# A change to a kernel

A Trainium2 kernel in raw Bass. Each change is traced through the code before it is run; then its result is given, and at the end why.

## The kernel

This version passes the check below. Parts that the changes do not touch are left out, as marked.

~~~python
from contextlib import ExitStack
import concourse.bass as bass
from concourse import mybir
import numpy as np
STAGES = (0, 1, 2, 3, 4, 5, 6, 7)
ALU = mybir.AluOpType
ACT = mybir.ActivationFunctionType
AX = mybir.AxisListType
F32 = mybir.dt.float32
F32R = mybir.dt.float32r
BF16 = mybir.dt.bfloat16
U32 = mybir.dt.uint32
P = 128
B, S, D = 4, 512, 128
TPC = S // P
NT = B * TPC
T = B * S
H8, HD8 = 16, 8
LN_EPS = 1e-5
NEG = -1.0e30
def tiles(c, n=TPC):
    return bass.ds(c * n, n)
# ... lines 23 to 28 stand in the diff
    def did(self, ins):
        self.n += 1
        ins.then_inc(self.sem, 1)
        return self.n
    def wait(self, n=None):
        self.eng.wait_ge(self.sem, self.base + (self.n if n is None else n))
    def then(self, ins):
        self.did(ins)
        self.wait()
    def end(self):
        assert self.n == self.total, (self.sem, self.n, self.total)
class Shared:
    def __init__(self, nc, ctx, weights, extra):
        self.nc, self.weights, self.extra = nc, weights, extra
        self.x = ctx.enter_context(nc.sbuf_tensor("x_resid", [P, NT, D], F32))
        self.xnT = ctx.enter_context(nc.sbuf_tensor("xnT", [P, T], F32))
        self.ident = ctx.enter_context(nc.sbuf_tensor("ident", [P, P], F32))
        self.identb = ctx.enter_context(nc.sbuf_tensor("identb", [P, P], BF16))
        self.mhalf = ctx.enter_context(nc.sbuf_tensor("mhalf", [P, NT], F32))
        self.sems, self.old_sems, self.fresh, self.stale = ExitStack(), ExitStack(), [], []
        order = list(weights.values())
# ... lines 50 to 55 stand in the diff
            self.outs = nc.dram_tensor("expert_rows", [2 * T + SLOTS7, D], F32, kind="Internal").ap()
    def sem(self, name):
        s = self.sems.enter_context(self.nc.semaphore(name))
        self.fresh.append(s)
        return s
    def stage_over(self):
        self.old_sems.close()
        self.old_sems, self.sems = self.sems, ExitStack()
        self.stale, self.fresh = self.fresh, []
    def w(self, stage):
        buf = self.wbuf[list(self.weights).index(stage) % 2]
        out, at = {}, 0
        for name, rows, n in self.weights[stage][1]:
            out[name] = buf[0:rows, at:at + n]
            at += n
        return out
    def spare(self, ctx, name, stage, n):
        order = list(self.weights)
        at = order.index(stage) + 1
# ... lines 75 to 78 left out
        return ctx.enter_context(self.nc.sbuf_tensor(name, [P, n], F32))[:, :]
    def gen(self, w):
        out, at = {}, 0
# ... lines 82 to 89 left out
    def load_next(self, eng, stage):
        for s in self.stale:
            eng.sem_clear(s)
        order = list(self.weights)
        at = order.index(stage) + 1
        if at < len(order):
            self.load_weights(eng, order[at])
class LayerNorm:
    def __init__(self, sh, ctx, tag, ps=None, src=None, keep=None, affine=None, split=False):
# ... lines 99 to 103 left out
        self.sh, self.ps, self.keep, self.affine = sh, ps, keep, affine
        self.src = sh.x if src is None else src
        sb = lambda n, shape: ctx.enter_context(nc.sbuf_tensor(f"{tag}_{n}", shape, F32))
        sem = lambda n: sh.sem(f"{tag}_{n}")
# ... lines 108 to 110 left out
        self.xn = keep if keep is not None else sb("ln_xn", [P, 2, TPC, D])
        self.s_stats, self.s_mv = sem("ln_stats_done"), sem("ln_moments_done")
        self.s_eps, self.s_rstd = sem("ln_eps_added"), sem("ln_rstd_done")
        self.s_xn, self.s_T, self.ready = sem("ln_scaled"), sem("ln_transposed"), sem("xnT_ready")
# ... lines 115 to 133 left out
    def stats_of(self, dve, c):
        nc = self.sh.nc
        for t in range(c * TPC, (c + 1) * TPC):
            nc.vector.bn_stats(self.stats[:, t, :], self.src[:, t, :]).then_inc(self.s_stats, 1)
        for t in range(c * TPC, (c + 1) * TPC):
            dve.wait_ge(self.s_stats, t + 1)
            nc.vector.bn_aggr(self.mv[:, t, :], self.stats[:, t, :]).then_inc(self.s_mv, 1)
    def scaled(self, dve, c):
        dve.wait_ge(self.s_rstd, c + 1)
        if c >= 2 and self.keep is None:
            dve.wait_ge(self.s_T, c - 1)
        for i in range(TPC):
            t = c * TPC + i
            self.sh.nc.vector.tensor_scalar(self.xn_tile(c, i), self.src[:, t, :], self.mv[:, t, 0:1],
                                            self.rstd[:, t:t + 1], ALU.subtract, ALU.mult).then_inc(self.s_xn, 1)
# ... lines 149 to 159 left out
    def rstd_of(self, pool, c):
        nc = self.sh.nc
        ts = slice(c * TPC, (c + 1) * TPC)
        pool.wait_ge(self.s_mv, (c + 1) * TPC)
        nc.gpsimd.tensor_scalar(self.rstd[:, ts], self.mv[:, ts, 1], LN_EPS, 1.0,
                                ALU.add, ALU.mult).then_inc(self.s_eps, 1)
        pool.wait_ge(self.s_eps, c + 1)
        nc.gpsimd.tensor_tensor(self.rstd[:, ts], self.rstd[:, ts], self.sh.mhalf[:, ts],
                                ALU.pow).then_inc(self.s_rstd, 1)
    def turned(self, pe, c, ps=None):
        if ps is None:
            ps = self.ps[c % 2]
            if c >= 2:
                pe.wait_ge(self.ready, c - 1)
        for i in range(TPC):
            pe.wait_ge(self.s_xn, c * TPC + i + 1)
            last = self.sh.nc.tensor.transpose(ps[:, i * P:(i + 1) * P], self.xn_tile(c, i),
                                               self.sh.ident[:, :])
        last.then_inc(self.s_T, 1)
    def copied(self, act, c, ps=None):
        nc = self.sh.nc
        act.wait_ge(self.s_T, c + 1)
        dst, ps = self.sh.xnT[:, c * S:(c + 1) * S], self.ps[c % 2][:, :] if ps is None else ps
# ... lines 183 to 203 left out
class SplitWeights:
    def __init__(self, sh, ctx, tag, pieces):
        self.nc, self.tag, self.pieces, self.parts = sh.nc, tag, pieces, []
        for n, piece in enumerate(pieces):
            self.parts.append([ctx.enter_context(sh.nc.sbuf_tensor(f"{tag}_w{n}_{m}", [P, piece.shape[1]], F32R))
# ... lines 209 to 218 left out
def ranks(nc, st, rank, s, before, gt, eq, parts=(0, 1, 2)):
# ... lines 220 to 230 left out
def make_before(nc, pool, before, e, sem):
    nc.gpsimd.memset(before[:, :, :], 1.0).then_inc(sem, 1)
    pool.wait_ge(sem, 1)
    nc.gpsimd.affine_select(out=before[:, :, :], in_=before[:, :, :], compare_op=ALU.is_gt, fill=0.0,
                            base=0, pattern=[[1, e], [-1, e]], channel_multiplier=0).then_inc(sem, 1)
# ... lines 236 to 242 left out
def gated_linear_attention(sh, stage, heads=4, dk=32, dv=64, rank=32, gate_norm=32.0, rms_eps=1e-5):
    nc, w, tag = sh.nc, sh.w(stage), f"s{stage}"
    E, W = heads * dv, P // TPC
# ... lines 246 to 249 left out
    with ExitStack() as ctx:
        sb = lambda m, shape, dt=F32: ctx.enter_context(nc.sbuf_tensor(f"{tag}_{m}", shape, dt))
        sem = lambda m: sh.sem(f"{tag}_{m}")
        bank = lambda m, n=1: ctx.enter_context(nc.psum_tensor(f"{tag}_{m}", [P, n, S], F32))
        odd = [bank(f"odd_jobs{i}")[:, 0, :] for i in range(2)]
        ps_a, ps_o = bank("pair_products", heads), bank("o", 2)
        ln = LayerNorm(sh, ctx, tag, [ps_o[:, 0, :], ps_o[:, 1, :]])
        qT, kT, b = sb("qT", [P, 2, S]), sb("kT", [P, 2, S]), sb("decay_sums", [P, 2, S])
        gk, z, soft, g = sb("gk", [rank, S]), sb("z", [P, S]), sb("softplus", [P, S]), sb("log_decay", [P, S])
        v, gate = sb("v", [P, 2, TPC, E]), sb("gate", [P, 2, TPC, E])
# ... lines 260 to 268 left out
        tri = sb("tri", [P, P])
# ... lines 270 to 275 left out
        turn = sb("wait_carrier", [P, 1])
        masks = sb("masks", [P, len(low) + 1, W])
        s_const, s_mask = sem("constants_made"), sem("mask_steps")
# ... lines 279 to 290 left out
        s_y, s_x = sem("y_ready"), sem("x_updated")
# ... lines 292 to 322 left out
        part = lambda k: slice(k * TPC * heads // 2, (k + 1) * TPC * heads // 2)
# ... lines 324 to 335 left out
        block = ctx.enter_context(nc.Block())
        @block.sync
        def _(sp):
            sh.load_next(sp, stage)
            for c in range(B):
                if c < 2:
                    sp.wait_ge(s_cleared, c + 1)
                sp.wait_ge(s_qk, 2 * c + 1)
                for h in range(heads):
                    rows = slice(h * dk, (h + 1) * dk)
                    sp.dma_start(qx[rows, c % 2, h, :], qT[rows, c % 2, :]).then_inc(s_qx[c % 2], 16)
# ... lines 347 to 704 left out
        def _(dve):
# ... lines 706 to 908 left out
                else:
                    mean_square_half(0)
                    mean_square_half(1)
            gated_half(0)
# ... lines 913 to 923 stand in the diff
    n = TPC * groups
    assert g == 4
    by_group = lambda a: a.rearrange("p t (h k) -> p (t h) k", h=groups)
    region = lambda k, m: small[:, k, 0:TPC * m].rearrange("p (t m) -> p t m", t=TPC)
    s4 = by_group(s).rearrange("p n (a b) -> p n a b", a=2)
    pmax, psum = (small[:, k, 0:2 * n].rearrange("p (n a) -> p n a", a=2) for k in (0, 1))
    best, pair, grank, allowed = (small[:, k, 0:n] for k in (2, 3, 4, 5))
    masked, rank, total = region(0, e), region(1, e), region(2, 1)
# ... lines 932 to 942 left out
    if part == 2:
        wide = allowed.unsqueeze(2).broadcast_to([P, n, g])
        st.then(nc.vector.tensor_tensor(by_group(masked), by_group(s), wide, ALU.mult))
        st.then(nc.vector.scalar_tensor_tensor(out=by_group(masked), in0=wide, scalar=-1.0, in1=by_group(masked),
                                               op0=ALU.add, op1=ALU.add))
    if part in (2, 3, 4):
        ranks(nc, st, rank, masked, before[:, :, :], gt[:, :, :, :], eq[:, :, :, :], (part - 2,))
    if part == 5:
        st.then(nc.vector.scalar_tensor_tensor(out=masked, in0=rank, scalar=top - 0.5, in1=s,
                                               op0=ALU.is_lt, op1=ALU.mult))
        st.then(nc.vector.tensor_reduce(total, masked, AX.X, ALU.add))
# ... lines 954 to 960 stand in the diff
    n_shared = f_shared // P
    route_steps = sum(part_steps)
    n_parts = len(part_steps)
    units = n_exp * f_exp // P + n_shared
    total = B * units
    K, LAG, DEEP = 3 * n_exp, 3, 4
    with ExitStack() as ctx:
        sb = lambda n, shape, dt=F32: ctx.enter_context(nc.sbuf_tensor(f"{tag}_{n}", shape, dt))
        sem = lambda n: sh.sem(f"{tag}_{n}")
        bank = lambda n, shape=(P, S), dt=F32: ctx.enter_context(nc.psum_tensor(f"{tag}_{n}", list(shape), dt))
# ... lines 971 to 974 left out
        ps_route = bank("route")
        ps_combT = ps_route[:, 256:512].bitcast(BF16)
        ln = LayerNorm(sh, ctx, tag, [ps_comb[0], ps_yT], split=True)
# ... lines 978 to 981 left out
        silu = sb("silu", [P, 2, S])
        gated = sb("gated", [P, 2, S])
        hidden = sb("hidden", [P, DEEP, S])
        hid_hi, hid_lo = (sb(f"hidden_{m}", [P, DEEP, S], F32R) for m in ("hi", "lo"))
        yT = sb("yT_in_sbuf", [P, S])
        comb = sb("comb", [P, TPC, n_exp])
# ... lines 988 to 992 left out
        small = sb("small", [P, 6, TPC * n_exp])
        pick = sb("pick", [P, n_exp], BF16)
        sel = sb("sel", [P, units - n_shared, P], BF16)
        before = sb("before", [P, n_exp, n_exp], BF16)
        gt = sb("gt", [P, TPC, n_exp, n_exp], BF16)
        eq = sb("eq", [P, TPC, n_exp, n_exp], BF16)
        s_pick, s_sel, s_before, s_zero = sem("pick_made"), sem("sel_made"), sem("before_made"), sem("parts_cleared")
        s_logits, s_scores = sem("logits_ready"), sem("scores_ready")
        s_route = sem("route_steps")
        s_partsT, s_combT = sem("parts_transposed"), sem("combT_ready")
        s_up, s_silu = sem("gate_up_ready"), sem("silu_ready")
# ... lines 1004 to 1009 stand in the diff
        def gated_before(n):
            c, u = divmod(n, units)
            return c * (units - n_shared) + max(u - n_shared, 0)
# ... lines 1013 to 1018 stand in the diff
            for part in range(3):
                pool.wait_ge(s_pick, part + 1)
                nc.gpsimd.affine_select(out=pick[:, :], in_=pick[:, :], compare_op=ALU.not_equal, fill=1.0,
                                        base=-part * n_exp, pattern=[[-1, n_exp]],
                                        channel_multiplier=1).then_inc(s_pick, 1)
# ... lines 1024 to 1028 left out
            split.gpsimd(pool, range(2, 3))
            ln.rstd_of(pool, 3)
            split.gpsimd(pool, range(3, 6))
            for n in range(total):
# ... lines 1033 to 1038 stand in the diff
        @block.tensor
        def _(pe):
            pe.wait_ge(sh.wsem[stage], 16)
            def logits(first, n):
                pe.wait_ge(ln.ready, first + n)
                out = ps_logits(first, n)
                for t in range(n * TPC):
                    at = (first * TPC + t) * P
                    last = nc.tensor.matmul(out[:, t, :], sh.xnT[:, at:at + P], w["router"], start=True, stop=True)
                last.then_inc(s_logits, 1)
            def gate_up(n):
# ... lines 1050 to 1161 left out
        def _(dve):
# ... lines 1163 to 1186 left out
            dve.wait_ge(s_before, 2)
# ... lines 1188 to 1192 left out
            for n in range(total):
                c, u = divmod(n, units)
                dve.wait_ge(s_silu, n + 1)
                if n >= DEEP:
                    dve.wait_ge(s_lo, n - DEEP + 1)
                if u < n_shared:
                    nc.vector.tensor_tensor(hidden[:, n % DEEP, :], silu[:, n % 2, :], ps_up[n % 2][:, :],
                                            ALU.mult).then_inc(s_hidden, 1)
                else:
                    nc.vector.tensor_tensor(gated[:, n % 2, :], silu[:, n % 2, :], ps_up[n % 2][:, :],
                                            ALU.mult).then_inc(s_gated, 1)
                    dve.wait_ge(s_gated, gated_before(n) + 1)
                    nc.vector.tensor_tensor(hidden[:, n % DEEP, :], gated[:, n % 2, :], ps_comb[n % 2][:, :],
                                            ALU.mult).then_inc(s_hidden, 1)
# ... lines 1207 to 1210 left out
                        dve.wait_ge(s_scores, 2)
                    dve.wait_ge(s_partsT, c + 1)
                    route_part(c + 1, u - 1)
# ... lines 1214 to 1219 stand in the diff
    with ExitStack() as ctx:
        sb = lambda m, shape, dt=F32: ctx.enter_context(nc.sbuf_tensor(f"{tag}_{m}", shape, dt))
        sem = lambda m: sh.sem(f"{tag}_{m}")
        bank = lambda m, shape=(P, S): ctx.enter_context(nc.psum_tensor(f"{tag}_{m}", list(shape), F32))
        ps_a = [bank(f"a{i}") for i in range(2)]
        ps_b = [bank(f"b{i}") for i in range(2)]
        ps_y = [bank(f"y{i}", (P, TPC, D)) for i in range(2)]
        ps_t = [bank(f"t{i}") for i in range(2)]
        ln = LayerNorm(sh, ctx, tag, ps_t, split=True)
        wt = [w[name].rearrange("p (k o) -> p k o", k=n) for name in ("h1", "h2")]
        split = SplitWeights(sh, ctx, tag, [w["w1"], w["w2"]] + [m[:, k, :] for m in wt for k in range(n)])
        silu = sb("silu", [P, 2, S])
# ... lines 1232 to 1236 left out
        s_up, s_silu, s_h0 = sem("gate_up_ready"), sem("silu_ready"), sem("h0_ready")
# ... lines 1238 to 1240 left out
        s_y, s_x = sem("y_summed"), sem("x_updated")
        clear = 7 in sh.weights
        if clear:
            empty = sb("empty_slots", [P, SLOTS7 // P, D + 1])
            empty_i = sb("empty_int", [P, SLOTS7 // P], mybir.dt.int32)
        s_empty = sem("empty_slots_made")
        block = ctx.enter_context(nc.Block())
        @block.sync
        def _(sp):
            sh.load_next(sp, stage)
            if clear:
                sp.wait_ge(s_empty, 3)
                sp.dma_start(sh.disp[0:SLOTS7].rearrange("(p r) d -> p r d", p=P), empty[:, :, :]).then_inc(
                    sh.slots_cleared, 16)
                sp.dma_start(sh.outs[0:2 * T].rearrange("(p r) d -> p r d", p=P), empty[:, :, 0:D]).then_inc(
                    sh.slots_cleared, 16)
                sp.wait_ge(sh.slots_cleared, 32)
# ... lines 1258 to 1420 left out
        for name, lag, part in TEMPLATE:
# ... lines 1422 to 1431 left out
def causal_attention(sh, stage, ctx, ln, probs, p1, p2, po, pm, wst, qk_bias, s_wst, wv, wo, v_bias, o_bias, scale,
                     before_scalar, before_vector, before_tensor, norm_gpsimd, after_norm_gpsimd, hs=None, extra=None, later_scalar=None, out_ready=None):
    nc, tag = sh.nc, f"s{stage}"
    SLOTS = 3
    sb = lambda m, shape, dt=F32: ctx.enter_context(nc.sbuf_tensor(f"{tag}_{m}", shape, dt))
    sem = lambda m: sh.sem(f"{tag}_{m}")
# ... lines 1438 to 1445 left out
    wide = sb("max_wide", [P, 2, TPC, 4, 32])
# ... lines 1447 to 1456 left out
    s_oq, s_turn = sem("o_quad_in_sbuf"), sem("o_quad_transposed")
    s_rec, s_norm = sem("recip_done"), sem("o_normalised")
    s_oT, s_oTs, s_y, s_x = sem("o_transposed"), sem("oT_in_sbuf"), sem("y_ready"), sem("x_updated")
# ... lines 1460 to 1463 left out
    block = ctx.enter_context(nc.Block())
# ... lines 1465 to 1470 left out
    def _(sp):
        if extra:
            sp.dma_start(extra[0], extra[1]).then_inc(extra[2], 16)
        sh.load_next(sp, stage)
# ... lines 1475 to 1480 left out
        nc.gpsimd.affine_select(out=mask[:, S - P:], in_=mask[:, S - P:], compare_op=ALU.is_ge, fill=NEG,
                                base=0, pattern=[[-1, P]], channel_multiplier=1).then_inc(s_mask, 1)
# ... lines 1483 to 1587 left out
        def turn(q):
            pe.wait_ge(s_oq, q + 1)
            for i in range(TPC):
                last = nc.tensor.transpose(po[:, i * P:(i + 1) * P], oq[:, i * P:(i + 1) * P], sh.ident[:, :])
            last.then_inc(s_turn, 1)
# ... lines 1593 to 1664 left out
        st = Steps(dve, s_setup, 0, SETUP)
# ... lines 1666 to 1745 left out
def low_rank_attention(sh, stage):
    nc, w, tag = sh.nc, sh.w(stage), f"s{stage}"
    R = 64
    with ExitStack() as ctx:
        bank = lambda m, shape=(P, S): ctx.enter_context(nc.psum_tensor(f"{tag}_{m}", list(shape), F32))
# ... lines 1751 to 1756 left out
        ln = LayerNorm(sh, ctx, tag, p1, split=True)
# ... lines 1758 to 1791 left out
        flat = [[part[:, k, :, :, :].rearrange("p h r d -> p (h r d)") for part in wst] for k in range(2)]
# ... lines 1793 to 1799 left out
    width = sum(n for _, n in L2_SEGMENTS)
    with ExitStack() as ctx:
        bank = lambda m, shape=(P, S): ctx.enter_context(nc.psum_tensor(f"{tag}_{m}", list(shape), F32))
        sem = lambda m: sh.sem(f"{tag}_{m}")
# ... lines 1804 to 1811 left out
        ln = LayerNorm(sh, ctx, tag, p1, src=sh.hs, affine=(w["ln1_g"], w["ln1_b"]), split=True)
# ... lines 1813 to 1816 left out
        flat = probs[:, :, :, :].rearrange("p a x n -> p (a x n)")
# ... lines 1818 to 1821 left out
        first = sum(m for _, m in L2_SEGMENTS[:2])
# ... lines 1823 to 1894 left out
def generated_mlp(sh, stage, hid=512):
# ... lines 1896 to 1899 left out
        sb = lambda m, shape, dt=F32: ctx.enter_context(nc.sbuf_tensor(f"{tag}_{m}", shape, dt))
        sem = lambda m: sh.sem(f"{tag}_{m}")
        bank = lambda m, shape=(P, S): ctx.enter_context(nc.psum_tensor(f"{tag}_{m}", list(shape), F32))
        ps_h = [bank(f"h{i}") for i in range(4)]
        ps_y = [bank(f"y{i}", (P, TPC, D)) for i in range(2)]
        ps_t = [bank(f"t{i}") for i in range(2)]
        ln = LayerNorm(sh, ctx, tag, ps_t, src=sh.hs, affine=(w["ln2_g"], w["ln2_b"]))
        h = sb("h", [P, 4, S])
        s_h, s_gelu, s_y, s_x, s_bias = (sem("h_summed"), sem("h_ready"), sem("y_summed"), sem("x_updated"),
                                         sem("bias_added"))
        block = ctx.enter_context(nc.Block())
        @block.gpsimd
        def _(pool):
            for c in range(B):
                ln.rstd_of(pool, c)
            for c in range(B):
                pool.wait_ge(ln.s_xn, (c + 1) * TPC)
                ts = slice(c * TPC, (c + 1) * TPC)
                nc.gpsimd.tensor_tensor(sh.x[:, ts, :], sh.x[:, ts, :],
                                        gen["cm_b"].unsqueeze(1).broadcast_to([P, TPC, D]), ALU.add).then_inc(s_bias, 1)
# ... lines 1920 to 1968 left out
        sh.hs = ctx.enter_context(nc.sbuf_tensor("hs", [P, NT, D], F32))
# ... lines 1970 to 1982 left out
        first = [("v", 0, u) for u in range(2, 2 * TPC)] if g == 0 else []
# ... lines 1984 to 1995 left out
def full_attention(sh, stage, heads=16, dh=64):
# ... lines 1997 to 2060 left out
        def _(sp):
            sh.load_next(sp, stage)
# ... lines 2063 to 2312 left out
def dispatched_ffn(sh, stage, n_exp=8, hid=512, top=2):
# ... lines 2314 to 2316 left out
    U = top * NT
# ... lines 2318 to 2320 left out
    with ExitStack() as ctx:
# ... lines 2322 to 2328 left out
        ROW = D + 1
# ... lines 2330 to 2470 left out
            def turn(e):
                pe.wait_ge(s_rows[e % 3], 16 * (e // 3 + 1))
                if e >= 2:
                    pe.wait_ge(s_rowsT, e - 1)
                for i in range(n_slot):
                    last = nc.tensor.transpose(ps_t[e % 2][:, i * P:(i + 1) * P], rows[:, e % 3, i, 0:D], sh.ident[:, :])
                last.then_inc(s_turn, 1)
# ... lines 2478 to 2563 left out
            def give_slots(c):
                ts = slice(c * TPC, (c + 1) * TPC)
                dve.wait_ge(s_count, c + 1)
                within = ps_count[c % 2][:, 0:TPC * K16].rearrange("p (t k e) -> p t k e", t=TPC, k=top)
                st.then(nc.vector.tensor_tensor(slot_of[:, ts, :, :], within, every(run[:, :, :], TPC), ALU.add))
                st.did(nc.vector.tensor_tensor(run[:, :, :], run[:, :, :], ps_count[c % 2][:, TPC * K16:(TPC + 1) * K16].rearrange(
                    "p (k e) -> p k e", k=top), ALU.add))
                keep(ts, 0).then_inc(s_idx, 1)
# ... lines 2572 to 2640 left out
def program(nc, x_in, weights, extra, out):
    with ExitStack() as ctx:
        sh = Shared(nc, ctx, weights, extra)
        sem = lambda n: ctx.enter_context(nc.semaphore(n))
        s_x, s_zero, s_id, s_half, s_out = (sem("x_loaded"), sem("ident_cleared"), sem("ident_made"),
                                            sem("mhalf_made"), sem("x_stored"))
        with nc.Block() as block:
            @block.sync
            def _(sp):
                for c in range(B):
                    sp.dma_start(sh.x[:, c * TPC:(c + 1) * TPC, :],
                                 x_in[c].rearrange("(t p) d -> p t d", p=P)).then_inc(s_x, 16)
                sh.load_weights(sp, list(weights)[0])
                sp.wait_ge(s_x, 16 * B)
            @block.gpsimd
            def _(pool):
                nc.gpsimd.memset(sh.mhalf[:, :], -0.5).then_inc(s_half, 1)
                for n, m in enumerate((sh.ident, sh.identb)):
                    nc.gpsimd.memset(m[:, :], 0.0).then_inc(s_zero, 1)
                    pool.wait_ge(s_zero, n + 1)
                    nc.gpsimd.affine_select(out=m[:, :], in_=m[:, :], compare_op=ALU.not_equal, fill=1.0,
                                            base=0, pattern=[[-1, P]], channel_multiplier=1).then_inc(s_id, 1)
# ... lines 2663 to 2665 left out
        with nc.Block() as block:
            @block.sync
            def _(sp):
                for c in range(B):
                    sp.dma_start(out[c].rearrange("(t p) d -> p t d", p=P),
                                 sh.x[:, c * TPC:(c + 1) * TPC, :]).then_inc(s_out, 16)
                sp.wait_ge(s_out, 16 * B)
        sh.old_sems.close()
# ... lines 2674 to 2680 stand in the diff
    6: full_attention,
    7: dispatched_ffn,
}
def _t(a):
    import numpy as np
    return np.moveaxis(a, -1, 0).reshape(a.shape[-1], -1)
def _fold(a):
    k = a.shape[0] // P
    return a.reshape(k, P, -1).transpose(1, 0, 2).reshape(P, -1)
# ... lines 2690 to 2699 left out
def _layout(stage, a):
    import numpy as np
    cat = lambda *parts: np.concatenate(parts, axis=1)
# ... lines 2703 to 2706 left out
    if stage == 1:
        down = cat(_fold(_t(a["w2_s"])), _fold(a["w2_e"].transpose(0, 2, 1).reshape(-1, D)))
        return [("router", _t(a["w_gate"])), ("gate", cat(_t(a["w1_s"]), _t(a["w1_e"]))),
                ("up", cat(_t(a["w3_s"]), _t(a["w3_e"]))), ("down", down)]
    if stage == 2:
        factor = np.concatenate([a["q_a"].transpose(2, 0, 1).reshape(64, -1), a["k_a"].transpose(2, 0, 1).reshape(64, -1)])
        other = np.concatenate([a["q_b"].transpose(1, 0, 2).reshape(64, -1), a["k_b"].transpose(1, 0, 2).reshape(64, -1)])
# ... lines 2714 to 2722 stand in the diff
            return cat(_t(a["ca_" + p + "_w"]), _stacked(ca_b[:2 * D]), _rows(ca_b[2 * D:]),
                       _t(a["cp_" + p + "_w"]), _rows(a["cp_" + p + "_b"]), _t(a["cf_" + p + "_w"]), _col(cf_b),
                       _fold(_t(a["cm_" + p + "_w"])), _rows(a["cm_" + p + "_b"]))
# ... lines 2726 to 2749 left out
def kernel(**inputs):
# ... lines 2751 to 2755 left out
    x_in = nc.dram_tensor("x_in", [B, S, D], F32, kind="ExternalInput").ap()
# ... lines 2757 to 2776 left out
~~~

## The check

Each version is built for the chip and then run in the instruction-level simulator with its race detector on. The run must end, and the outputs must be finite and agree with the reference within bounds. A version can fail by a data race, a semaphore race, a deadlock, NaN or inf, wrong values, a read of memory that it has not written, or a refusal by the build. The simulator fills memory that was never written with NaN and refuses most reads of bytes that still belong to an earlier tile. The race detector takes semaphore waits and drains, with what follows from them, as order. Queue order serves between TensorE's matmuls and transposes, except in the row-tile case below; on another engine it does not order a compute instruction's write after an earlier compute instruction's read, whatever the distance. It also counts as data races, when nothing orders them, two engines on one PSUM bank and 32-partition quadrant, reads included; two matmuls from different row tiles of one tiling mode into one bank and quadrant; and two Pool instructions in which different Q7 cores both read or both write the same 16 partitions, the cores being counted from each operand's start partition. A wait on an engine's compute instruction covers its earlier compute instructions. Most reads of SBUF or PSUM bytes last written under another tensor's name are refused, padding included.

## Change 1, to the kernel above

~~~diff
--- before.py
+++ after.py
@@ -23,6 +23,9 @@
 def cols(c, n=S):
     return bass.ds(c * n, n)
 SLOTS7 = 2 * T
+SORT_TILES = T // P + 7
+SORT_ROWS = 8 * T + 1024
+SORT_CLEARS = 9
 class Steps:
     def __init__(self, eng, sem, base, total):
         self.eng, self.sem, self.base, self.total, self.n = eng, sem, base, total, 0
@@ -50,6 +53,10 @@
         width = [max([w.shape[1] for w, _ in order[i::2]] or [1]) for i in range(2)]
         self.wbuf = [ctx.enter_context(nc.sbuf_tensor(f"wbuf{i}", [P, width[i]], F32)) for i in range(2)]
         self.wsem = {s: ctx.enter_context(nc.semaphore(f"weights_loaded_{s}")) for s in weights}
+        if 3 in weights:
+            self.fields_cleared = ctx.enter_context(nc.semaphore("fields_cleared"))
+            self.by_expert = nc.dram_tensor("rows_by_expert", [SORT_ROWS, D + 1], F32, kind="Internal").ap()
+            self.by_token = nc.dram_tensor("rows_by_token", [2 * T, D], F32, kind="Internal").ap()
         if 7 in weights:
             self.slots_cleared = ctx.enter_context(nc.semaphore("slots_cleared"))
             self.disp = nc.dram_tensor("dispatched", [SLOTS7 + 2 * T, D + 1], F32, kind="Internal").ap()
@@ -913,11 +920,6 @@
             gated_half(1)
             residual_half(0)
             residual_half(1)
-def route_top1(nc, st, part, s, comb, before, gt, eq, small):
-    rank = small[:, 0, :].rearrange("p (t e) -> p t e", t=TPC)
-    ranks(nc, st, rank, s, before[:, :, :], gt[:, :, :, :], eq[:, :, :, :], (part,))
-    if part == 3:
-        st.then(nc.vector.tensor_scalar(comb, rank, 0.5, None, ALU.is_lt))
 def route_groups(nc, st, part, s, comb, before, gt, eq, small, groups=4, top_groups=2, top=4):
     e = s.shape[2]
     g = e // groups
@@ -954,7 +956,6 @@
         st.then(nc.vector.tensor_scalar(total, total, 1e-6, None, ALU.add))
         st.then(nc.vector.reciprocal(total, total))
         st.then(nc.vector.tensor_tensor(comb, masked, total.broadcast_to([P, TPC, e]), ALU.mult))
-ROUTE_TOP1_STEPS = (1, 2, 2, 1, 5)
 ROUTE_GROUPS_STEPS = (5, 6, 3, 2, 2, 5, 5)
 def routed_ffn(sh, stage, n_exp, f_exp, f_shared, score_func, route, part_steps):
     nc, w, tag = sh.nc, sh.w(stage), f"s{stage}"
@@ -1004,6 +1005,11 @@
         s_gated, s_hidden = sem("gated_done"), sem("hidden_ready")
         s_hi, s_lo = sem("hidden_hi_ready"), sem("hidden_lo_ready")
         s_down, s_yT, s_turned, s_x = sem("down_done"), sem("yT_copied"), sem("y_turned"), sem("x_updated")
+        clear = 3 in sh.weights
+        if clear:
+            empty = sb("empty_rows", [P, NT, D + 1])
+            empty_i = sb("empty_int", [P, NT], mybir.dt.int32)
+        s_empty = sem("empty_rows_made")
         block = ctx.enter_context(nc.Block())
         def ps_logits(c, n):
             return ps_route[:, c * TPC * n_exp:(c + n) * TPC * n_exp].rearrange("p (t e) -> p t e", e=n_exp)
@@ -1013,6 +1019,13 @@
         @block.sync
         def _(sp):
             sh.load_next(sp, stage)
+            if clear:
+                sp.wait_ge(s_empty, 3)
+                for at in range(0, SORT_ROWS, T):
+                    n = min(T, SORT_ROWS - at) // P
+                    sp.dma_start(sh.by_expert[at:at + n * P].rearrange("(p r) d -> p r d", p=P),
+                                 empty[:, 0:n, :]).then_inc(sh.fields_cleared, 16)
+                sp.wait_ge(sh.fields_cleared, 16 * SORT_CLEARS)
         @block.gpsimd
         def _(pool):
             nc.gpsimd.memset(pick[:, :], 0.0).then_inc(s_pick, 1)
@@ -1033,6 +1046,11 @@
                 if n % UPP == 0 and n < units - 2 * UPP:
                     block_no = n // UPP + 2
                     split.gpsimd(pool, range(3 * block_no, 3 * block_no + 3))
+                if n == units and clear:
+                    nc.gpsimd.iota(empty_i[:, :], pattern=[[1, NT]], base=T, channel_multiplier=NT).then_inc(s_empty, 1)
+                    nc.gpsimd.memset(empty[:, :, 0:D], 0.0).then_inc(s_empty, 1)
+                    pool.wait_ge(s_empty, 2)
+                    nc.gpsimd.tensor_copy(empty[:, :, D], empty_i[:, :]).then_inc(s_empty, 1)
                 pool.wait_ge(s_hi, n + 1)
                 nc.gpsimd.tensor_tensor(hid_lo[:, n % DEEP, :], hidden[:, n % DEEP, :],
                                         hid_hi[:, n % DEEP, :].bitcast(F32), ALU.subtract).then_inc(s_lo, 1)
@@ -1214,6 +1232,352 @@
                 if u == LAG + 1 and c >= 1:
                     update(c - 1)
             update(B - 1)
+def sorted_ffn(sh, stage, n_exp=8, f_exp=256, f_shared=256):
+    nc, w, tag = sh.nc, sh.w(stage), f"s{stage}"
+    n_f, n_sh = f_exp // P, f_shared // P
+    assert n_f == 2 and n_sh == 2
+    J, WIDE, RING = SORT_TILES, 3 * f_exp, 6
+    n_each = n_exp * TPC
+    with ExitStack() as ctx:
+        sb = lambda m, shape, dt=F32: ctx.enter_context(nc.sbuf_tensor(f"{tag}_{m}", shape, dt))
+        sem = lambda m: sh.sem(f"{tag}_{m}")
+        bank = lambda m: ctx.enter_context(nc.psum_tensor(f"{tag}_ps_{m}", [P, S], F32))
+        ps_t = [bank(f"turned{i}") for i in range(2)]
+        ps_gu = [bank(f"gate_up{i}") for i in range(2)]
+        ps_h = [bank(f"hidden{i}") for i in range(2)]
+        ps_route, ps_y = bank("route"), bank("y")
+        ps_out = [ps_route, ps_y]
+        xn = sb("xn", [P, NT, D + 1])
+        ln = LayerNorm(sh, ctx, tag, ps_t, keep=xn[:, :, 0:D])
+        ones, tri = sb("ones", [P, P], BF16), sb("tri", [P, P], BF16)
+        before = sb("before", [P, n_exp, n_exp])
+        AT_RUN, AT_LIMIT = n_exp, 2 * n_exp
+        AT_J = AT_LIMIT + n_exp * NT
+        AT_ROW = AT_J + J
+        AT_TOKEN = AT_ROW + J
+        numbers_i = sb("numbers_int", [P, AT_TOKEN + NT], mybir.dt.int32)
+        numbers = sb("numbers", [P, AT_TOKEN])
+        top, best = sb("top", [P, TPC]), sb("best", [P, TPC])
+        val = sb("val", [P, TPC, n_exp])
+        chosen = sb("chosen", [P, NT, n_exp], BF16)
+        slot_of, picked = sb("slot_of", [P, TPC, n_exp]), sb("picked", [P, TPC, n_exp])
+        where, idx = sb("where", [P, NT]), sb("idx", [P, NT], U32)
+        filled, n_tiles = sb("filled", [P, n_exp, NT]), sb("n_tiles", [P, n_exp])
+        ahead, first = sb("ahead", [P, n_exp, n_exp]), sb("first_tile", [P, n_exp])
+        step = sb("row_step", [P, n_exp])
+        past, moved = sb("past", [P, J, n_exp - 1]), sb("moved", [P, J, n_exp - 1])
+        table, table_i = sb("table", [P, 2, J]), sb("table_int", [P, 2, J], mybir.dt.int32)
+        silu_s, hid_s = sb("shared_silu", [P, n_sh, S]), sb("shared_hidden", [P, 2, n_sh, S])
+        rows, rowsT = sb("rows", [P, RING, D + 1]), sb("rowsT", [P, 3, P])
+        place_i = sb("place_int", [P, J], U32)
+        silu_e, hid_e = sb("silu", [P, 2, f_exp]), sb("hidden", [P, 2, f_exp])
+        hidT = sb("hiddenT", [P, 2, f_exp])
+        y = sb("y", [P, J, D])
+        back = sb("back", [P, NT, D])
+        run = numbers[:, AT_RUN:AT_LIMIT]
+        s_const, s_before, s_int, s_number = sem("constants_made"), sem("before_made"), sem("numbers_made"), sem("numbers_ready")
+        s_route = sem("route_steps")
+        s_logits, s_chosen, s_count = sem("logits_ready"), sem("choices_ready"), sem("counts_ready")
+        s_idx, s_table, s_put = sem("idx_ready"), sem("table_ready"), sem("rows_put")
+        s_up, s_silu, s_hid = sem("shared_gate_up_ready"), sem("shared_silu_ready"), sem("shared_hidden_ready")
+        s_sdown, s_x = sem("shared_down_done"), sem("x_updated")
+        s_rows = [sem(f"rows_loaded{i}") for i in range(RING)]
+        s_turn, s_rowsT, s_gu = sem("rows_transposed"), sem("rowsT_ready"), sem("gate_up_ready")
+        s_esilu, s_hide, s_hturn, s_hidT = sem("silu_ready"), sem("hidden_ready"), sem("hidden_transposed"), sem("hiddenT_ready")
+        s_down, s_y, s_placed, s_out = sem("down_done"), sem("y_ready"), sem("places_ready"), sem("y_stored")
+        s_back = [sem(f"rows_back{c}") for c in range(B)]
+        block = ctx.enter_context(nc.Block())
+        def ps_logits(c):
+            return ps_t[c % 2][:, 0:n_each].rearrange("p (t e) -> p t e", t=TPC)
+        def ps_count(c):
+            return (ps_y, ps_route)[c % 2][:, 0:n_each + n_exp]
+        @block.sync
+        def _(sp):
+            sh.load_next(sp, stage)
+            sp.wait_ge(s_table, 1)
+            _, at = nc.values_load_multi_w_load_instructions(
+                table_i[0:1, 1, :], engines=[mybir.EngineType.SP], min_val=0, max_val=SORT_ROWS - P,
+                skip_runtime_bounds_check_because="the rows are counted from tiles of tokens, at most so many")
+            sp.wait_ge(s_put, 16 * NT)
+            for j in range(J):
+                if j >= RING:
+                    sp.wait_ge(s_turn, j - RING + 1)
+                    sp.wait_ge(s_placed, j - RING + 1)
+                sp.dma_start(rows[:, j % RING, :], sh.by_expert[bass.ds(at[j], P), :]).then_inc(s_rows[j % RING], 16)
+            sp.wait_ge(s_out, 16 * J)
+            for c in range(B):
+                sp.dma_start(back[:, tiles(c), :], sh.by_token[c * S:(c + 1) * S].rearrange(
+                    "(t p) d -> p t d", p=P)).then_inc(s_back[c], 16)
+        @block.gpsimd
+        def _(pool):
+            part = lambda at, n: numbers_i[:, at:at + n]
+            nc.gpsimd.iota(part(0, n_exp), pattern=[[-1, n_exp]], base=n_exp, channel_multiplier=0).then_inc(s_int, 1)
+            nc.gpsimd.iota(part(AT_RUN, n_exp), pattern=[[T, n_exp]], base=0, channel_multiplier=0).then_inc(s_int, 1)
+            nc.gpsimd.iota(part(AT_TOKEN, NT), pattern=[[P, NT]], base=0, channel_multiplier=1).then_inc(s_int, 1)
+            ln.rstd_of(pool, 0)
+            nc.gpsimd.iota(part(AT_LIMIT, n_exp * NT), pattern=[[T, n_exp], [P, NT]], base=0,
+                           channel_multiplier=0).then_inc(s_int, 1)
+            nc.gpsimd.iota(part(AT_J, J), pattern=[[1, J]], base=0, channel_multiplier=0).then_inc(s_int, 1)
+            nc.gpsimd.iota(part(AT_ROW, J), pattern=[[P, J]], base=0, channel_multiplier=0).then_inc(s_int, 1)
+            nc.gpsimd.memset(ones[:, :], 1.0).then_inc(s_const, 1)
+            nc.gpsimd.memset(tri[:, :], 1.0).then_inc(s_const, 1)
+            ln.rstd_of(pool, 1)
+            pool.wait_ge(s_const, 2)
+            nc.gpsimd.affine_select(out=tri[:, :], in_=tri[:, :], compare_op=ALU.is_gt, fill=0.0, base=0,
+                                    pattern=[[1, P]], channel_multiplier=-1).then_inc(s_const, 1)
+            ln.rstd_of(pool, 2)
+            make_before(nc, pool, before, n_exp, s_before)
+            ln.rstd_of(pool, 3)
+            pool.wait_ge(sh.fields_cleared, 16 * SORT_CLEARS)
+            for c in range(B):
+                pool.wait_ge(s_idx, c + 1)
+                for t in range(c * TPC, (c + 1) * TPC):
+                    nc.gpsimd.indirect_dma_start(sh.by_expert, bass.IndirectOffsetOnAxis(ap=idx[:, t:t + 1], axis=0),
+                                                 xn[:, t, :], None).then_inc(s_put, 16)
+            for j in range(J):
+                pool.wait_ge(s_placed, j + 1)
+                pool.wait_ge(s_y, j + 1)
+                nc.gpsimd.indirect_dma_start(sh.by_token, bass.IndirectOffsetOnAxis(ap=place_i[:, j:j + 1], axis=0),
+                                             y[:, j, :], None).then_inc(s_out, 16)
+        @block.tensor
+        def _(pe):
+            pe.wait_ge(sh.wsem[stage], 16)
+            def logits(c):
+                pe.wait_ge(ln.ready, c + 1)
+                for i in range(TPC):
+                    at = (c * TPC + i) * P
+                    last = nc.tensor.matmul(ps_logits(c)[:, i, :], sh.xnT[:, at:at + P], w["router"], start=True, stop=True)
+                last.then_inc(s_logits, 1)
+            def count(c):
+                pe.wait_ge(s_chosen, c + 1)
+                if c == 0:
+                    pe.wait_ge(s_const, 3)
+                if c >= 2:
+                    pe.wait_ge(s_idx, c - 1)
+                ps, n = ps_count(c), n_each
+                flat = chosen[:, tiles(c), :].rearrange("p t e -> p (t e)")
+                nc.tensor.matmul(ps[:, 0:n], tri[:, :], flat, start=True, stop=False, skip_group_check=True)
+                for i in range(1, TPC):
+                    nc.tensor.matmul(ps[:, i * n_exp:n], ones[:, :], flat[:, 0:n - i * n_exp], start=False,
+                                     stop=(i == TPC - 1), skip_group_check=True)
+                for i in range(TPC):
+                    last = nc.tensor.matmul(ps[:, n:n + n_exp], ones[:, :], flat[:, i * n_exp:(i + 1) * n_exp],
+                                            start=(i == 0), stop=(i == TPC - 1), skip_group_check=True)
+                last.then_inc(s_count, 1)
+            def shared_up(c, f):
+                pe.wait_ge(ln.ready, c + 1)
+                if c:
+                    pe.wait_ge(s_hid, (c - 1) * n_sh + f + 1)
+                for m, ps in zip(("gate", "up"), (ps_gu, ps_h)[f]):
+                    last = nc.tensor.matmul(ps[:, :], w[m][:, f * P:(f + 1) * P], sh.xnT[:, cols(c)], start=True, stop=True)
+                last.then_inc(s_up, 1)
+            def shared_down(c):
+                pe.wait_ge(s_hid, (c + 1) * n_sh)
+                pe.wait_ge(*((s_x, c) if c else (s_idx, B - 1)))
+                for i in range(TPC):
+                    for f in range(n_sh):
+                        last = nc.tensor.matmul(ps_y[:, i * P:(i + 1) * P], hid_s[:, c % 2, f, i * P:(i + 1) * P],
+                                                w["down"][:, f * P:(f + 1) * P], start=(f == 0 and i == 0),
+                                                stop=(f == n_sh - 1), skip_group_check=True)
+                last.then_inc(s_sdown, 1)
+            for c in range(2):
+                ln.turned(pe, c)
+                logits(c)
+            count(0)
+            shared_up(0, 0)
+            pe.wait_ge(s_chosen, 1)
+            ln.turned(pe, 2)
+            logits(2)
+            count(1)
+            shared_up(0, 1)
+            pe.wait_ge(s_chosen, 2)
+            ln.turned(pe, 3)
+            logits(3)
+            count(2)
+            shared_up(1, 0)
+            count(3)
+            shared_down(0)
+            shared_up(1, 1)
+            shared_down(1)
+            for c in range(2, B):
+                for f in range(n_sh):
+                    shared_up(c, f)
+                shared_down(c)
+            pe.wait_ge(s_table, 1)
+            _, at = nc.values_load_multi_w_load_instructions(
+                table_i[0:1, 0, :], engines=[mybir.EngineType.PE], min_val=0, max_val=(n_exp - 1) * WIDE,
+                skip_runtime_bounds_check_because="each is the number of experts that lie before, times their width")
+            def turn(j):
+                pe.wait_ge(s_rows[j % RING], 16 * (j // RING + 1))
+                pe.wait_ge(*((s_rowsT, j - 1) if j >= 2 else (s_chosen, B)))
+                nc.tensor.transpose(ps_t[j % 2][:, 0:P], rows[:, j % RING, 0:D], sh.ident[:, :]).then_inc(s_turn, 1)
+            def gate_up(j):
+                pe.wait_ge(s_rowsT, j + 1)
+                pe.wait_ge(*((s_hide, j - 1) if j >= 2 else (s_hid, B * n_sh)))
+                nc.tensor.matmul(ps_gu[j % 2][:, :], rowsT[:, j % 3, :], w["experts"][:, bass.ds(at[j], 2 * f_exp)],
+                                 start=True, stop=True).then_inc(s_gu, 1)
+            def turn_hidden(j):
+                pe.wait_ge(s_hide, j + 1)
+                if j >= 2:
+                    pe.wait_ge(s_hidT, j - 1)
+                for f in range(n_f):
+                    last = nc.tensor.transpose(ps_h[j % 2][:, f * P:(f + 1) * P], hid_e[:, j % 2, f * P:(f + 1) * P],
+                                               sh.ident[:, :])
+                last.then_inc(s_hturn, 1)
+            def down(j):
+                pe.wait_ge(s_hidT, j + 1)
+                if j >= 2:
+                    pe.wait_ge(s_y, j - 1)
+                else:
+                    pe.wait_ge(*((s_idx, B), (s_x, B))[j])
+                for f in range(n_f):
+                    w_f = w["experts"][:, 2 * f_exp + f * P:]
+                    last = nc.tensor.matmul(ps_out[j % 2][:, 0:D], hidT[:, j % 2, f * P:(f + 1) * P],
+                                            w_f[:, bass.ds(at[j], D)], start=(f == 0), stop=(f == n_f - 1))
+                last.then_inc(s_down, 1)
+            turn(0)
+            turn(1)
+            for j in range(J + 2):
+                if j < J:
+                    gate_up(j)
+                if j + 2 < J:
+                    turn(j + 2)
+                if j >= 2:
+                    down(j - 2)
+                if 1 <= j <= J:
+                    turn_hidden(j - 1)
+        @block.scalar
+        def _(act):
+            def shared_silu(c, f):
+                act.wait_ge(s_up, c * n_sh + f + 1)
+                nc.scalar.activation(silu_s[:, f, :], (ps_gu, ps_h)[f][0][:, :], ACT.Silu).then_inc(s_silu, 1)
+            def take_rows(j):
+                act.wait_ge(s_turn, j + 1)
+                if j >= 3:
+                    act.wait_ge(s_gu, j - 2)
+                nc.scalar.copy(rowsT[:, j % 3, :], ps_t[j % 2][:, 0:P]).then_inc(s_rowsT, 1)
+            ln.copied(act, 0)
+            ln.copied(act, 1)
+            shared_silu(0, 0)
+            ln.copied(act, 2)
+            shared_silu(0, 1)
+            ln.copied(act, 3)
+            for c in range(1, B):
+                for f in range(n_sh):
+                    shared_silu(c, f)
+            take_rows(0)
+            take_rows(1)
+            for j in range(J + 2):
+                if j < J:
+                    act.wait_ge(s_gu, j + 1)
+                    nc.scalar.activation(silu_e[:, j % 2, :], ps_gu[j % 2][:, 0:f_exp], ACT.Silu).then_inc(s_esilu, 1)
+                if j + 2 < J:
+                    take_rows(j + 2)
+                if j >= 2:
+                    act.wait_ge(s_down, j - 1)
+                    nc.scalar.copy(y[:, j - 2, :], ps_out[j % 2][:, 0:D]).then_inc(s_y, 1)
+        @block.vector
+        def _(dve):
+            st = Steps(dve, s_route, 0, B * 7 + 10)
+            wide = lambda a: a.unsqueeze(2).broadcast_to([P, a.shape[1], n_exp])
+            every = lambda a, n: a.unsqueeze(1).broadcast_to([P, n] + list(a.shape[1:]))
+            desc, limit = numbers[:, 0:n_exp], numbers[:, AT_LIMIT:AT_J].rearrange("p (e t) -> p e t", e=n_exp)
+            of_j, row_j = numbers[:, AT_J:AT_ROW], numbers[:, AT_ROW:AT_TOKEN]
+            def choose(c):
+                dve.wait_ge(s_logits, c + 1)
+                st.then(nc.vector.tensor_reduce(top[:, :], ps_logits(c), AX.X, ALU.max))
+                st.then(nc.vector.tensor_tensor(val[:, :, :], ps_logits(c), wide(top[:, :]), ALU.is_equal))
+                st.then(nc.vector.tensor_tensor(val[:, :, :], val[:, :, :], every(desc, TPC), ALU.mult))
+                st.then(nc.vector.tensor_reduce(best[:, :], val[:, :, :], AX.X, ALU.max))
+                nc.vector.tensor_tensor(chosen[:, tiles(c), :], val[:, :, :], wide(best[:, :]),
+                                        ALU.is_equal).then_inc(s_chosen, 1)
+            def give_slots(c):
+                dve.wait_ge(s_count, c + 1)
+                within = ps_count(c)[:, 0:n_each].rearrange("p (t e) -> p t e", t=TPC)
+                st.then(nc.vector.tensor_tensor(slot_of[:, :, :], within, every(run, TPC), ALU.add))
+                st.did(nc.vector.tensor_tensor(picked[:, :, :], slot_of[:, :, :], chosen[:, tiles(c), :], ALU.mult))
+                nc.vector.tensor_tensor(run, run, ps_count(c)[:, n_each:], ALU.add).then_inc(s_number, 1)
+                st.wait()
+                st.then(nc.vector.tensor_reduce(where[:, tiles(c)], picked[:, :, :], AX.X, ALU.add))
+                nc.vector.tensor_copy(idx[:, tiles(c)], where[:, tiles(c)]).then_inc(s_idx, 1)
+                dve.wait_ge(s_number, 3 + c)
+            def tables():
+                st.then(nc.vector.tensor_tensor(filled[:, :, :], run.unsqueeze(2).broadcast_to([P, n_exp, NT]), limit,
+                                                ALU.is_gt))
+                st.then(nc.vector.tensor_reduce(n_tiles[:, :], filled[:, :, :], AX.X, ALU.add))
+                dve.wait_ge(s_before, 2)
+                st.then(nc.vector.tensor_tensor(ahead[:, :, :], every(n_tiles[:, :], n_exp), before[:, :, :], ALU.mult))
+                st.did(nc.vector.tensor_scalar(step[:, :], n_tiles[:, :], float(-P), float(T), ALU.mult, ALU.add))
+                st.then(nc.vector.tensor_reduce(first[:, :], ahead[:, :, :], AX.X, ALU.add))
+                st.then(nc.vector.tensor_tensor(past[:, :, :], every(first[:, 1:], J),
+                                                of_j.unsqueeze(2).broadcast_to([P, J, n_exp - 1]), ALU.is_le))
+                st.did(nc.vector.tensor_tensor(moved[:, :, :], past[:, :, :], every(step[:, 0:n_exp - 1], J), ALU.mult))
+                st.then(nc.vector.tensor_reduce(table[:, 0, :], past[:, :, :], AX.X, ALU.add))
+                st.did(nc.vector.tensor_scalar(table[:, 0, :], table[:, 0, :], float(WIDE), None, ALU.mult))
+                st.then(nc.vector.tensor_reduce(table[:, 1, :], moved[:, :, :], AX.X, ALU.add))
+                st.end()
+                nc.vector.tensor_tensor(table[:, 1, :], table[:, 1, :], row_j, ALU.add).then_inc(s_number, 1)
+                dve.wait_ge(s_number, 3 + B)
+                nc.vector.tensor_copy(table_i[:, :, :], table[:, :, :]).then_inc(s_table, 1)
+            def shared_hidden(c, f):
+                dve.wait_ge(s_silu, c * n_sh + f + 1)
+                if c >= 2:
+                    dve.wait_ge(s_sdown, c - 1)
+                nc.vector.tensor_tensor(hid_s[:, c % 2, f, :], silu_s[:, f, :], (ps_gu, ps_h)[f][1][:, :],
+                                        ALU.mult).then_inc(s_hid, 1)
+            def add_shared(c):
+                dve.wait_ge(s_sdown, c + 1)
+                nc.vector.tensor_tensor(sh.x[:, tiles(c), :], sh.x[:, tiles(c), :],
+                                        ps_y[:, :].rearrange("p (t d) -> p t d", t=TPC), ALU.add).then_inc(s_x, 1)
+            ln.stats_of(dve, 0)
+            ln.stats_of(dve, 1)
+            ln.scaled(dve, 0)
+            ln.stats_of(dve, 2)
+            ln.scaled(dve, 1)
+            ln.stats_of(dve, 3)
+            dve.wait_ge(s_int, 6)
+            nc.vector.tensor_copy(numbers[:, :], numbers_i[:, 0:AT_TOKEN]).then_inc(s_number, 1)
+            nc.vector.tensor_copy(xn[:, :, D], numbers_i[:, AT_TOKEN:]).then_inc(s_number, 1)
+            dve.wait_ge(s_number, 2)
+            choose(0)
+            ln.scaled(dve, 2)
+            give_slots(0)
+            choose(1)
+            shared_hidden(0, 0)
+            ln.scaled(dve, 3)
+            give_slots(1)
+            choose(2)
+            shared_hidden(0, 1)
+            give_slots(2)
+            choose(3)
+            give_slots(3)
+            tables()
+            for f in range(n_sh):
+                shared_hidden(1, f)
+            add_shared(0)
+            add_shared(1)
+            for c in range(2, B):
+                for f in range(n_sh):
+                    shared_hidden(c, f)
+                add_shared(c)
+            for j in range(J + 1):
+                if j < J:
+                    dve.wait_ge(s_rows[j % RING], 16 * (j // RING + 1))
+                    nc.vector.tensor_copy(place_i[:, j:j + 1], rows[:, j % RING, D:D + 1]).then_inc(s_placed, 1)
+                    dve.wait_ge(s_esilu, j + 1)
+                    if j >= 2:
+                        dve.wait_ge(s_hturn, j - 1)
+                    nc.vector.tensor_tensor(hid_e[:, j % 2, :], silu_e[:, j % 2, :], ps_gu[j % 2][:, f_exp:],
+                                            ALU.mult).then_inc(s_hide, 1)
+                if j >= 1:
+                    dve.wait_ge(s_hturn, j)
+                    if j >= 3:
+                        dve.wait_ge(s_down, j - 2)
+                    nc.vector.tensor_copy(hidT[:, (j - 1) % 2, :], ps_h[(j - 1) % 2][:, 0:f_exp]).then_inc(s_hidT, 1)
+            for c in range(B):
+                dve.wait_ge(s_back[c], 16)
+                nc.vector.tensor_tensor(sh.x[:, tiles(c), :], sh.x[:, tiles(c), :], back[:, tiles(c), :],
+                                        ALU.add).then_inc(s_x, 1)
 def ternary_ffn(sh, stage, hid=512):
     nc, w, tag = sh.nc, sh.w(stage), f"s{stage}"
     n = hid // P
@@ -2674,7 +3038,7 @@
 RUN = {
     0: gated_linear_attention,
     1: lambda sh, s: routed_ffn(sh, s, 16, 64, 128, ACT.Sigmoid, route_groups, ROUTE_GROUPS_STEPS),
-    3: lambda sh, s: routed_ffn(sh, s, 8, 256, 256, ACT.Copy, route_top1, ROUTE_TOP1_STEPS),
+    3: sorted_ffn,
     2: low_rank_attention,
     4: generated_block,
     5: ternary_ffn,
@@ -2714,9 +3078,9 @@
         return [("a", factor), ("b", other), ("v", _t(a["v_w"])), ("o", _t(a["o_w"])), ("v_b", _rows(a["v_b"])),
                 ("o_b", _rows(a["o_b"]))]
     if stage == 3:
-        down = cat(_fold(_t(a["w_down_s"])), _fold(a["down"].transpose(0, 2, 1).reshape(-1, D)))
-        return [("router", _t(a["router"])), ("gate", cat(_t(a["w_gate_s"]), _t(a["gate"]))),
-                ("up", cat(_t(a["w_up_s"]), _t(a["up"]))), ("down", down)]
+        experts = [part for e in range(8) for part in (_t(a["gate"][e]), _t(a["up"][e]), _fold(_t(a["down"][e])))]
+        return [("router", _t(a["router"])), ("gate", _t(a["w_gate_s"])), ("up", _t(a["w_up_s"])),
+                ("down", _fold(_t(a["w_down_s"]))), ("experts", cat(*experts))]
     if stage == 4:
         def column(p):
             ca_b, cf_b = a["ca_" + p + "_b"], a["cf_" + p + "_b"]
~~~

### Trace

1. Hunks in order.
- Constants: SORT_TILES = 16+7 = 23, SORT_ROWS = 16384+1024 = 17408, SORT_CLEARS = 9.
- Shared: semaphore fields_cleared, DRAM by_expert [17408,129] and by_token [4096,128].
- route_top1 and its steps are removed.
- routed_ffn (now stage 1 only): tiles empty and empty_int, semaphore s_empty, nine clearing DMAs on SP, four Pool instructions at n == units.
- sorted_ffn: new, eight PSUM banks, its own semaphores, dynamic offsets on SP and PE, two sets of indirect scatters.
- RUN[3] and the stage 3 weight layout change.

2. Clearing. `range(0, SORT_ROWS, T)` gives 0, 2048, ..., 16384: nine trips. Eight move n=16 and the last n=8, so 9*16 = 144 matches `16 * SORT_CLEARS`. On Pool, the iota and memset take s_empty to 2, the copy waits for 2 and raises it to 3, and SP waits for 3. SP waits for all 144 before its block ends, so `empty` is not released under a DMA. The iota gives 2048+16p+r, from 2048 to 4095. Stage 1 grows by about 8.3 KiB, while the same function formerly ran stage 3 with 18 units against 9 here and twice the split weights, so growth is covered.

3. Weights. The old row width was 8+3*2304 = 6920 and the new one is 8+256*3+6144 = 6920. Each expert is gate 256, up 256, folded down 256. The largest offset is 7*768 = 5376: gate_up ends at 5888. For down f=1 the slice starts at 640 and has 5504 columns, and 5376+128 = 5504. All are inside.

4. Step counts. choose has 4 counted steps and give_slots 3, so 28 for B=4; tables has filled, n_tiles, ahead, step, first, past, moved, reduce, scale, reduce = 10. The total of 38 equals `B * 7 + 10`. s_number is 2 after the copies, 3+c after each give_slots (3 to 6), and 7 = 3+B in tables.

5. Arithmetic. val is 8-e at maxima, so best picks the earliest expert, as top-1 requires. tri keeps m>p, so its matmul counts earlier tokens of a tile; for i=1..3 ones times `flat[:, 0:n-i*n_exp]` adds earlier tiles. The second group's start clears bits of the bank only after the first group has finished. The row is 128j plus the sum of (2048-128*n_tiles) over past experts = e*2048+128(j-first[e]). The extreme is 14336+128*22 = 17152, below the 17280 bound. Tiles needed are at most 16+7 = 23, so every token row of by_token is written.

6. Could PSUM banks clash in the first phase? logits(c) shares ps_t[c%2] with the transpose, but waits `ln.ready` c+1. turned(2) follows `pe.wait_ge(s_chosen, 1)` and turned(3) follows 2. count(0) and count(2) use ps_y, count(1) and count(3) use ps_route; count(2) waits s_idx 1, count(3) waits 2. shared_down(0) waits s_idx 3, after the last read of ps_y. down(0) waits s_idx 4, down(1) waits s_x 4. turn(0) and turn(1) wait s_chosen 4. No pair is open.

7. Could the shared part deadlock? PE: count(0), shared_up(0,0), then turned(2), which needs scaled(2), issued by DVE right after choose(0). ACT needs s_up 1 before copied(2), already issued. turned(3) needs scaled(3), behind shared_hidden(0,0), whose silu is done. shared_down(1) needs s_hid 4 and s_x 1; DVE issues hidden(1,*) and then add_shared(0), whose s_sdown 1 comes from shared_down(0). shared_up(1,1) needs s_hid 2. It advances. silu_s[f] is rewritten only after shared_up(c,f), which waited for the hidden product that read it.

8. DVE write after read without queue order: choose(1) rewrites val, which the chosen(0) instruction read. In between, give_slots(0) waits s_count 1, and count(0) waited s_chosen 1. run is rewritten after the st.then of slot_of. picked is waited for before where. hid_s c>=2 waits s_sdown c-1.

9. Expert loop. j=0: gate_up waits rowsT 1 and s_hid 8; turn(2) waits rowsT 1. j=2: gate_up(2) waits s_hide 1, then turn(4), then down(0) waits s_hidT 1, produced in DVE iteration 1 after turn_hidden(0), then turn_hidden(1). j=12: take_rows(14) reuses slot 2 and waits s_gu 12, the gate_up(11) that read it. j=24: down(22) waits s_y 21, y(20) copied. hidT at DVE j>=3 waits s_down j-2. hid_e waits s_hturn j-1. rows slot j%6 waits s_turn and s_placed j-5, with one semaphore per slot, so no mixed completions. The last load of a slot, j=22, waits 17 on both.

10. DRAM. Scatters into by_expert wait `fields_cleared` 144; loads wait `s_put` 256; the read-back waits `s_out` 368. xn's column D is written before s_number 2 and covered by s_idx. The final add reads sh.x after add_shared, ordered through s_back, s_out, s_y, down(1) and s_x 4.

11. Do the by_token scatters overlap? Inside one DMA, padding names 2048+ρ for consecutive ρ, unique; in the short last field 2048+16p+r is unique too. Across DMAs, two experts whose last tiles are both tile k both pad row ρ=128k+127, so both write by_token[2048+ρ]. Pool waits only for s_placed and s_y, never for s_out between scatters. That is an unordered write pair in DRAM. The rows from 2048 up are never read (`c * S` stays below 2048), so values do not suffer. Whether the detector resolves data-dependent destinations is not shown; the Trainium skill's DMA page leaves ordering to the completion semaphore, and its uniqueness rule for indices is about one DMA. This remains a possible race.

12. Legality. Pool touches no PSUM, each DVE instruction has at most one PSUM tensor input, as the Trainium skill's PSUM page asks, and PSUM totals 8 banks. The scatters run on Pool. SP and PE each load 23 offsets; register supply is unseen. Semaphores added in stage 3 number under fifty.

13. Weighing: values, counts, bank order and progress all close. The one open item is the overlap of discarded padding rows in by_token. It depends on the detector following indirect destinations. The riskiest read, the tile load from by_expert, is closed by `sp.wait_ge(s_put, 16 * NT)`. The forecast is a pass, with a data race as the main alternative.

Verdict before the run: it passes the check (chance of passing: 66 in 100).

### Result

The version failed with a data race.

~~~text
RaceCondition: Single-core race (core 0)
WRITE(rows_by_token) without proper synchronization with prior op WRITE(rows_by_token) that updates s3_y_stored to 48, but this WRITE only waited on s3_y_stored >= 0 since its last clear or decrement (16 increments before that are not counted). Both are SDMA packets (numbered per (queue, engine) ring, over the whole run, in the order their producers registered them): prior is packet #18 on SWDGE queue 0 (qPoolDynamic) engine 2; current is packet #21 on SWDGE queue 0 (qPoolDynamic) engine 2: same ring (engine 2), but no packet from #18 up to (not including) #21 carries DMB or WB, and a bit on t [cut]
Prior Instruction I-7007 :  PL DMACopy out=[dt.float32@rows_by_token_set:[[128, 4096], [1, 128]]] in=[dt.float32@s3_y_set+256:[[2944, 128], [1, 128]], dt.uint32@s3_place_int_set+2:[[23, 128], [1, 1]], R[Pool_last_index_7005]] queue=qPoolDynamic mode=Copy oob_is_err=True cce_op=AluOpType.bypass single_packet=False ant_dge_precooked=False  update:S[s3_y_stored]+=16
Current Instruction I-7022 :  PL DMACopy out=[dt.float32@rows_by_token_set:[[128, 4096], [1, 128]]] in=[dt.float32@s3_y_set+640:[[2944, 128], [1, 128]], dt.uint32@s3_place_int_set+5:[[23, 128], [1, 1]], R[Pool_last_index_7020]] queue=qPoolDynamic mode=Copy oob_is_err=True cce_op=AluOpType.bypass single_packet=False ant_dge_precooked=False  update:S[s3_y_stored]+=16
~~~

## Trying a fix

Step 11 found it: offsets `s3_y_set+256` and `+640` are tiles 2 and 5, two scatters sharing padding rows of `rows_by_token`. The prior takes `s3_y_stored` to 48; the current waited for 0. The message is cut. Each scatter needs all earlier ones complete, since any pair may overlap.

~~~diff
--- before.py
+++ after.py
@@ -1338,4 +1338,6 @@
                 pool.wait_ge(s_placed, j + 1)
                 pool.wait_ge(s_y, j + 1)
+                if j:
+                    pool.wait_ge(s_out, 16 * j)
                 nc.gpsimd.indirect_dma_start(sh.by_token, bass.IndirectOffsetOnAxis(ap=place_i[:, j:j + 1], axis=0),
                                              y[:, j, :], None).then_inc(s_out, 16)
~~~

Before scatter j exactly j scatters have been issued, so 16 * j on `s_out` means that all have landed, whatever rows they name. SP still waits for 368. The row loads depend on `s_turn` and `s_placed`, not on `s_out`, so the wait closes no cycle. The scatters into `by_expert` name distinct slots and need none. What remains is a later fault, such as wrong values, that the stop at tile 5 hid; a pass is likely. Chance of passing: 88 in 100.

The patched version stopped with an error in the simulator.

~~~text
RuntimeError: Attempt to update semaphore #167 s6_bo_ready but it's being used by a software dma
~~~

### A second try, on top of the first

The first fault is gone: stage 3 no longer stops, and another fault that it hid now shows. The simulator refuses an update of semaphore #167, `s6_bo_ready`, as in use by a software DMA. `sh.sem` takes stage semaphores from `self.sems`; `stage_over` closes that stack one stage later, so a later stage gets the same numbers. In `sorted_ffn` the Pool queue's scatters increment `s_put` and `s_out`, both made that way; #167 is likely one of them. `dispatched_ffn`, run last, hands none on. The new scatters set this off. A repair can keep both numbers from reuse. `Shared` already holds `fields_cleared` in the kernel-long `ctx`; the two belong beside it. The loads on SP are no software DMAs, so `s_rows` and `s_back` can stay.

~~~diff
--- before.py
+++ after.py
@@ -56,4 +56,6 @@
         if 3 in weights:
             self.fields_cleared = ctx.enter_context(nc.semaphore("fields_cleared"))
+            self.rows_put = ctx.enter_context(nc.semaphore("rows_put"))
+            self.y_stored = ctx.enter_context(nc.semaphore("y_stored"))
             self.by_expert = nc.dram_tensor("rows_by_expert", [SORT_ROWS, D + 1], F32, kind="Internal").ap()
             self.by_token = nc.dram_tensor("rows_by_token", [2 * T, D], F32, kind="Internal").ap()
@@ -1279,5 +1281,5 @@
         s_route = sem("route_steps")
         s_logits, s_chosen, s_count = sem("logits_ready"), sem("choices_ready"), sem("counts_ready")
-        s_idx, s_table, s_put = sem("idx_ready"), sem("table_ready"), sem("rows_put")
+        s_idx, s_table, s_put = sem("idx_ready"), sem("table_ready"), sh.rows_put
         s_up, s_silu, s_hid = sem("shared_gate_up_ready"), sem("shared_silu_ready"), sem("shared_hidden_ready")
         s_sdown, s_x = sem("shared_down_done"), sem("x_updated")
@@ -1285,5 +1287,5 @@
         s_turn, s_rowsT, s_gu = sem("rows_transposed"), sem("rowsT_ready"), sem("gate_up_ready")
         s_esilu, s_hide, s_hturn, s_hidT = sem("silu_ready"), sem("hidden_ready"), sem("hidden_transposed"), sem("hiddenT_ready")
-        s_down, s_y, s_placed, s_out = sem("down_done"), sem("y_ready"), sem("places_ready"), sem("y_stored")
+        s_down, s_y, s_placed, s_out = sem("down_done"), sem("y_ready"), sem("places_ready"), sh.y_stored
         s_back = [sem(f"rows_back{c}") for c in range(B)]
         block = ctx.enter_context(nc.Block())
~~~

Neither number can now pass to a compute semaphore, and `load_next` no longer clears them. Each is used in stage 3 alone, starts at 0 and is awaited at 256 and 368, so the counts hold. The cost is two more live semaphores in other stages, whose peak is not shown. A software DMA semaphore in left-out lines could meet the same refusal, and values are still unchecked. These weigh less than the likely pass. Chance of passing: 85 in 100.

The patched version passed the check.

The last run confirms both repairs together: the patched version passed, though it was not run on a chip. The patch cures the fault for the check. Waiting for `16 * j` also orders scatters that share no row and gives up their overlap; the sorted stage is kept whole. That #167 was `s_put` or `s_out` stayed a likely reading; the pass fits it, but moving each alone was not tested.

## Why change 1 failed

The deciding rule is the DMA page of the Trainium skill: a completion semaphore orders two DMAs, while one queue of one engine does not order a write after an earlier write. Before the change stage 3 ran `routed_ffn`, whose result came with no such scatters.

The second rule is the simulator's: a compute instruction's update of a semaphore that a software DMA uses is refused, here under the name of a later stage's semaphore. Numbers taken through `sh.sem` return to the pool after the next stage. Holding those two for the whole kernel keeps them from that reuse.

A chip's outputs would not suffer from the overlap: only rows from 2048 up collide, and the read-back stops at `(c + 1) * S` = 2048 (not run).

On a chip. Only the checker objects to this; by the code and the pages no harm to the result on a chip follows (not run).

The trace in hindsight. Step 11 reached the exact fault: "That is an unordered write pair in DRAM." Step 13 then forecast a pass because "It depends on the detector following indirect destinations", and step 11 let "values do not suffer" soften it. The check as printed fails any data race, whether or not the bytes are read. The report shows that overlapping indirect scatters are caught. The 2048 tokens over 8 experts average 256 each, so several fields ending in the same tile was to be expected, not rare.

Step 11 should also say that ρ = 128k+127 is padding in both only when neither last tile is full. Step 2's growth is 16\*129\*4 + 64 = 8320 bytes, about 8.1 KiB rather than 8.3; nothing rests on it.

Step 12 counted the new semaphores but did not ask who gets their numbers after stage 3. `stage_over` shows the reuse; the simulator's refusal came to light in the second message. The step counts of step 4, the table bounds of step 5 and the slot waits of step 9 hold.

To carry over. When several indirect scatters go out without waiting for one another, work out every destination across the DMAs, padding rows included. An overlap in rows nobody reads may spare the chip's results but still fails a race check. Then ask who gets the number of a software DMA's semaphore once its stage is over.
